# A change to a kernel

A Trainium2 kernel in raw Bass. Each change is traced through the code before it is run; then its result is given, and at the end why.

## The inputs

From the reference program:

~~~python
kernel_name = 'mk_gnn_resnorm_d2_gnn_r8_7a89f3'
~~~

The reference program's inputs, by name, type and shape:

~~~text
x: float32 [12500, 64]
src: int32 [400000]
dst: int32 [400000]
edge_attr_64: float32 [400000, 64]
L0_gnn_W_fc: float32 [128, 64]
L0_gnn_b_fc: float32 [64]
L0_gnn_W_res: float32 [64, 64]
L0_gnn_b_res: float32 [64]
L1_gnn_Wm1: float32 [64, 64]
L1_gnn_bm1: float32 [64]
L1_gnn_We1: float32 [64, 64]
L1_gnn_be1: float32 [64]
L1_gnn_Ws1: float32 [64, 64]
L1_gnn_bs1: float32 [64]
L1_gnn_Wm2: float32 [64, 64]
L1_gnn_bm2: float32 [64]
L1_gnn_We2: float32 [64, 64]
L1_gnn_be2: float32 [64]
L1_gnn_Ws2: float32 [64, 64]
L1_gnn_bs2: float32 [64]
~~~

## The kernel

This version passes the check below. Parts that the changes do not touch are left out, as marked.

~~~python
from contextlib import ExitStack
import concourse.bass as bass
from concourse import mybir
F32 = mybir.dt.float32
F16 = mybir.dt.float16
BF16 = mybir.dt.bfloat16
I32 = mybir.dt.int32
I16 = mybir.dt.int16
U8 = mybir.dt.uint8
ALU = mybir.AluOpType
ACT = mybir.ActivationFunctionType
ENG = mybir.EngineType
AX = mybir.AxisListType
P = 128
EPS = 1e-5
WD = 4
N_NODES, N_EDGES = 12500, 400000
BLOCKS = -(-N_NODES // P)
REGIONS = ((0, 1, 0), (2, 1, 1), (8, 2, 1), (30, 4, 1))
FIRST = ((8, 8), (24, 4), (32, 3), (192, 2))
END = 76
# ... lines 22 to 24 left out
    found, step = [], 0
    for n, (b, wd, k) in enumerate(REGIONS):
        end = REGIONS[n + 1][0] if n + 1 < len(REGIONS) else END
        node = b * P
# ... lines 29 to 35 left out
    found, (all_runs, _) = [], runs()
# ... lines 37 to 44 left out
    found, steps = runs()
    cols = -(-steps // P)
    first = np.full(cols * P, 1.0e6, np.float32)
    offset = np.zeros(cols * P, np.float32)
    for node, wd, windows, k, s0 in found:
# ... lines 50 to 53 left out
def gnn_program(nc, step_c, x, src, dst, edge_attr, W_fc, b_fc, W_res, b_res,
                Wm1, bm1, We1, be1, Ws1, bs1, Wm2, bm2, We2, be2, Ws2, bs2, out):
    N, D = x.shape
    E = src.shape[0]
    assert (N, E) == (N_NODES, N_EDGES)
    T = E // P
# ... lines 60 to 66 left out
    BACK = max(k for _, _, _, k, _ in RUNS)
    CG = -(-CSTEPS // P)
    HIS = BLOCKS
    WIN = HIS * WD
    HALF = HIS // 2
    G, GW = 6, 8
    GI = WITH
    SG = -(-(T + BLOCKS - 1) // P)
    SPAD = SG * P
    BESIDE = 2 * GI * G
    LISTED = 1 + 2 * GI * (G + 1)
    ADDED = LISTED + 2 * (ITERS - GI)
# ... lines 79 to 88 stand in the diff
    FAR = 1.0e6
    FAR_E = 4.0e4
    NONE = 1000.0
    BITS, WIDE = 14, 1 << 14
    MID_S, MID_B = SPAD // 2, T // 2
    LOW, VC = 64, 2 * TC + 1
    CH = 512 // VC
    CW = CG * P
    spans_of = [(s0, (REG + [(0, 0, 0, 0, CW)])[n + 1][4], wd) for n, (_, _, wd, _, s0) in enumerate(REG)]
    PIECES = 16
    HB, RING = 4, 16
    AHEAD = RING - HB + 1
    at_once = lambda wd: HB if wd == WD else 2 * HB
# ... lines 102 to 110 stand in the diff
    assert TP * TC == T and GROUPS * EG == T and BLOCKS % NB == 0
    assert 3 * CG >= 64 and 4 * CG >= BLOCKS
# ... lines 113 to 115 left out
    with ctx:
        def sb(name, shape, dt=F32):
            return ctx.enter_context(nc.sbuf_tensor(name, shape, dt))
        def sem(name):
            return ctx.enter_context(nc.semaphore(name))
        def sems(name, n):
            return [sem(f"{name}{i}") for i in range(n)]
        x_pad = nc.dram_tensor("x_pad", [NPAD, D], F32).ap()
        x1_tab = nc.dram_tensor("x1_tab", [NPAD, D], F32).ap()
        y_tab = [nc.dram_tensor(f"y_tab{w}", [NPAD, 3 * w], BF16).ap() for w in (F1, D)]
        y_tab.append(y_tab[1])
# ... lines 127 to 134 stand in the diff
        early = sb("early", [P, YW0])
        msg = sb("msg", [P, 2 * G, 3 * F1], BF16)
        abuf = sb("abuf", [P, 2, HIS * P], F16)
        union = sb("union", [P, UNION])
        code_g = sb("code_g", [P, SPAD], F16)
# ... lines 140 to 147 stand in the diff
        epst = sb("epst", [P, 1])
        twofold = sb("twofold", [P, D])
# ... lines 150 to 153 left out
        step_no = sb("step_no", [P, SG])
        sc = sb("sc", [P, 2, CG])
        small = sb("small", [P, 19, CG])
# ... lines 157 to 163 stand in the diff
        w_y0 = sb("w_y0", [P, 2, D])
        w_cat = sb("w_cat", [P, 2, 2, D])
        bme = sb("bme", [P, 2, 3, D])
        ps = ctx.enter_context(nc.psum_tensor("ps", [P, 8, 512], F32))
        af = abuf[:, :, :].rearrange("p a c -> p (a c)").bitcast(F32)
        accf = acc[:, :, :].rearrange("p b d -> p (b d)")
        easf = early[:, :]
# ... lines 171 to 179 left out
        TW, HALO = TC * P, BACK * P
# ... lines 181 to 192 left out
        same16, past16, unc16 = (halves(union, HALO + TW + k * TW // 2, TW).bitcast(F16) for k in range(3))
        high = easf[0:TP, YW - TW:YW].bitcast(I32)
# ... lines 195 to 208 stand in the diff
            return ps[:, b, 0:CH * VC].rearrange("p (g v) -> p g v", v=VC)
# ... lines 210 to 224 stand in the diff
        used = [HIS * P // 2]
# ... lines 226 to 244 left out
        scaled_a, sum_a, square_a = (per_block(norm_tile(U)) for _ in range(3))
        assert used[0] <= HIS * P // 4
# ... lines 247 to 253 stand in the diff
        s_zero = sem("s_zero")
# ... lines 255 to 258 left out
        s_pick = sem("s_pick")
# ... lines 260 to 263 left out
        s_g = sems("s_g", 3)
        s_pt = sem("s_pt")
# ... lines 266 to 276 stand in the diff
        e_out = sem("e_out")
        made = sem("made")
        stepped = sem("stepped")
        evacd = sem("evacd")
        b_used = sems("b_used", 2)
        b_red = sems("b_red", 2)
        stored = sems("stored", 2)
        a_in = [sems(f"a_in{j}_", 2) for j in range(2)]
        a_used = [sems(f"a_used{j}_", 2) for j in range(2)]
        d_red = sems("d_red", 2)
        staged = [sems(f"staged{r}_", 2) for r in range(3)]
# ... lines 288 to 290 left out
        gsum = [sems(f"gsum{r}_", 2) for r in range(3)]
# ... lines 292 to 320 left out
        sp_turn = sem("sp_turn")
# ... lines 322 to 336 left out
        block = ctx.enter_context(nc.Block())
# ... lines 338 to 358 left out
        def load(engine, frm, n, top):
            _, v = nc.values_load_multi_w_load_instructions(
# ... lines 361 to 374 stand in the diff
        def _(dve):
            V = nc.vector
            count = [0]
            def step(ins, name=None):
                count[0] += 1
                ins.then_inc(s_v, 1)
# ... lines 381 to 390 stand in the diff
            by_step = lambda t: t.rearrange("p (g e) -> p g e", e=P)
            over = lambda t, n, m=P: t.unsqueeze(2).to_broadcast([P, n, m])
            lane0 = step_no[0:TP, 0:1]
            quad, node, blast, bfirst, spans, upto, upper = (tiles[0:TP, k, :] for k in range(7))
            quad_i, blast_i, bfirst_i = (tiles[0:TP, k, :].bitcast(I32) for k in range(7, 10))
            step_q = small[:, 1, 0:SG]
# ... lines 397 to 448 left out
            step(V.scalar_tensor_tensor(srcs, high, BITS, srcs, ALU.logical_shift_left, ALU.bitwise_or), "both")
# ... lines 450 to 481 left out
            step(V.tensor_copy(pick_g[0:TP, 2 * TC:2 * TC + 1], lane0))
            step(V.memset(pick_g[0:TP, 2 * TC + 1:2 * TC + 2], 1.0))
# ... lines 484 to 500 stand in the diff
                cols = slice(b * GP, min(b * GP + GP, SG))
                n = cols.stop - cols.start
                at, lanes = g_ps(b)[:, 0:n, :], lanef[:, 0:TC].unsqueeze(1).to_broadcast([P, n, TC])
# ... lines 504 to 510 left out
            step(V.tensor_scalar(tile_n, tile_n, float(T - 1), None, ALU.min))
            step(V.tensor_copy(gidx[:, 0, 0:SG], tile_n), "g_idx")
# ... lines 513 to 530 stand in the diff
            rel, tmp = accf[:, 0:CW], tmp_c
            step(V.tensor_tensor(small[:, 3, :], small[:, 17, :], small[:, 18, :], ALU.subtract))
            step(V.tensor_tensor(by_step(tmp), lanef[:, :].unsqueeze(1).to_broadcast([P, CG, P]),
                                 over(small[:, 3, :], CG), ALU.is_lt))
            for i in range(XITER + 1):
                if i < XITER:
# ... lines 537 to 539 left out
                    V.tensor_tensor(x_rest[i % 2], x_product_ps(i % 2), yparts[0][:, x_blocks(i), 0, 0:D],
                                    ALU.subtract).then_inc(x_left, 1)
# ... lines 542 to 576 left out
            for r in range(3):
# ... lines 578 to 707 left out
                if r:
                    for first, end in ((0, GI), (GI, ITERS))[0:1 + (GI < ITERS)]:
                        with dve.Fori(0, end - first) as i:
                            for j in range(2):
                                if first == 0:
                                    g_mark(i, j)
                                dve.wait_ge(a_used[j][1], i + (first + 2 + (r - 1) * ITERS))
                                V.tensor_reduce(part_d[:, j, 0:D],
                                                ps[:, 4 + j, 0:3 * D].rearrange("p (c d) -> p d c", c=3),
                                                AX.X, ALU.add).then_inc(d_red[j], 1)
                                dve.wait_ge(d_red[j], i + (first + 2 + (r - 1) * ITERS))
                                to = feat[:, bass.ds(i * 2 + (first * 2 + B0 + j), 1), :]
                                V.tensor_tensor(to, to, part_d[:, j:j + 1, 0:D], ALU.add).then_inc(s_add[r], 1)
                                if first == 0:
                                    before = i * (2 * (G + 1)) + (1 + j * (G + 1))
                                    dve.wait_ge(s_add[r], before + 1)
# ... lines 724 to 730 stand in the diff
                            g_mark(i + GI, j)
                            g_add(i + GI, j, i * (2 * G) + (ADDED + (0 if r else G + 2) + j * G))
# ... lines 733 to 772 stand in the diff
                dve.sem_inc(round_done, 1)
# ... lines 774 to 788 left out
        jobs = [(mark["path"], [(regs, 64, P, trT)])]
        for frm, name, to, cols in ((accf, "code_l", twice_h, CG), (tmp_c, "code_l", twice_l, CG),
                                    (rel_gf, "rel_g", code_g, SG), (src_gf, "src_g", src_g, SG)):
# ... lines 792 to 797 left out
        for g0 in range(0, len(pieces), 4):
            jobs.append((mark["dst_e"], pieces[g0:g0 + 4]))
# ... lines 800 to 808 stand in the diff
                    ready, items = jobs[n]
                    pe.wait_ge(s_v, ready)
                    if n >= 4:
                        pe.wait_ge(s_pc, n - 3)
                    for c, (frm, m, k, _) in enumerate(items):
                        last = pe.transpose(ps[0:m, n % 4, c * P:c * P + k], frm, ident[0:k, 0:k])
                    last.then_inc(s_pt, 1)
# ... lines 816 to 819 left out
            last.then_inc(s_pick, 1)
            pe.wait_ge(s_v, mark["sums"])
            nc.tensor.matmul(ps[0:TP, 6, 0:1], earlier, tiles[0:TP, 5, TC - 1:TC], start=True, stop=True)
            nc.tensor.matmul(ps[:, 6, 1:2], ones_t, tiles[0:TP, 5, TC - 1:TC], start=True, stop=True).then_inc(s_pick, 1)
            pe.wait_ge(s_v, mark["in_g"])
            for g in range(SG):
                last = nc.tensor.matmul(g_ps(g // GP)[:, g % GP, :], in_g[0:TP, g * P:(g + 1) * P], pick_g[0:TP, :],
# ... lines 827 to 836 stand in the diff
                return last
# ... lines 838 to 840 left out
            pe.wait_ge(s_v, mark["path"])
# ... lines 842 to 857 left out
            for r in range(3):
# ... lines 859 to 916 left out
                if r == 0:
# ... lines 918 to 949 left out
                    dense(1, 5, 0, HIS).then_inc(b_used[1], 1)
                    pe.wait_ge(b_red[1], ITERS + 2)
                if r:
                    for first, end in ((0, GI), (GI, ITERS))[0:1 + (GI < ITERS)]:
                        with pe.Fori(0, end - first) as i:
                            for j in range(2):
                                pe.wait_ge(d_red[j], i + (first + 1 + (r - 1) * ITERS))
                                for u in range(2):
                                    pe.wait_ge(a_in[j][u], i * 16 + 16 * (first + 1 + (r - 1) * ITERS))
# ... lines 959 to 965 stand in the diff
                            g_multiply(i + GI, j)
                if r == 0:
# ... lines 968 to 989 stand in the diff
        def _(pool):
# ... lines 991 to 1027 left out
            for r in range(3):
# ... lines 1029 to 1055 left out
                def g_fetch(it, j, spread=False):
                    pool.wait_ge(staged[r][j], it + 1)
                    pool.sem_inc(claimed, 1)
                    for k in range(G):
                        if spread and k == G // 2:
                            pool.wait_ge(a_used[1 - j][0], it + (1 + (r - 1) * ITERS + j))
                            pool.sem_inc(claimed, 1)
                        s = j * G + k
                        pool.indirect_dma_start(msg[:, s, 0:3 * width_of[r]], None, y_tab[r], bass.IndirectOffsetOnAxis(
                            ap=idx[:, s:s + 1], axis=0)).then_inc(gathered[r][j], 16)
# ... lines 1066 to 1090 stand in the diff
            act.sem_inc(evacd, 3)
            def prepare(first, end):
                for n in range(first, end):
# ... lines 1094 to 1101 stand in the diff
                            if to.shape == (m, k, 2):
                                frm = frm.unsqueeze(2).to_broadcast([m, k, 2])
                            last = A.activation(to, frm, ACT.Copy)
                    last.then_inc(s_pc, 1)
            for i in range(-1, XITER + 1):
                if i < XITER - 1:
# ... lines 1108 to 1111 left out
                    A.activation(x_turned_t[h], turned_ps(h, P), ACT.Copy).then_inc(x_turned, 1)
# ... lines 1113 to 1120 left out
            for r in range(3):
# ... lines 1122 to 1171 left out
                else:
                    act.wait_ge(ready, 1)
                    for b0, blocks, wd, deeps, s0 in REG:
                        upto, pair = steps_upto(wd, deeps)
                        with act.Fori(0, blocks // 2) as i:
                            for j in range(2):
# ... lines 1178 to 1180 left out
                                act.wait_ge(b_used[j], i + (b0 // 2 + 1 + j))
                                act.sem_inc(e_turn, 1)
                                for w in range(0, WPB, 2):
                                    act.wait_ge(stepped, i * pair + (upto[j][w + 2] + s0 + AHEAD))
                                    A.activation(abuf[:, j, :].rearrange("p (h w d) -> p w h d", w=WPB, d=WD)
# ... lines 1186 to 1192 stand in the diff
                            g_stage(i + GI, j)
# ... lines 1194 to 1206 stand in the diff
                        A.activation(easf[:, n * FB * D:n * FB * D + width], ps[:, n % 4, 0:width], ACT.Copy)\
                            .then_inc(e_out, 1)
            act.wait_ge(s_fin, 5)
            A.activation(root, mu, ACT.Sqrt, bias=epst[:, :], scale=1.0 / D).then_inc(s_root, 1)
        @block.sync
        def _(sp):
            sp.dma_start(dsts[:, HALO:HALO + TW], dst.rearrange("(p c) -> p c", p=TP)).then_inc(stored[0], 16)
# ... lines 1214 to 1248 left out
                    sp.dma_start(y0_rows[:, x_blocks(i - 1), :], ycols[0][:, x_blocks(i - 1), :]).then_inc(y_st, 16)
# ... lines 1250 to 1268 stand in the diff
                else:
                    sp.wait_ge(s_v, mark["prepared"])
                rows = (x_pad, x_pad, x1_tab)[r].rearrange("(b p) d -> p b d", p=P)
                x1_rows = x1_tab.rearrange("(b p) d -> p b d", p=P)
                y_rows = y_tab[r].rearrange("(b p) c -> p b c", p=P)
                if r == 1:
                    for i in range(NITER):
                        if i >= 2:
                            sp.wait_ge(a_turn, i - 1)
                        sp.dma_start(nrows[i % 2], rows[:, blocks_of(i), :]).then_inc(n_in[i % 2], 16)
# ... lines 1279 to 1305 left out
                if r == 0:
                    for b0, blocks, _, _, _ in REG:
                        with sp.Fori(0, blocks // 2) as i:
                            for j in range(2):
                                sp.wait_ge(evacd, i * (2 * WPB) + ((b0 + j + 1) * WPB + 3))
                                sp.sem_inc(sp_turn, 1)
                                sp.dma_start(a_dram[j][bass.ds(i + b0 // 2, 1), :, :, :]
                                             .rearrange("b u p c -> p (b u) c"),
# ... lines 1314 to 1329 stand in the diff
                with sp.Fori(0, ITERS - 1) as i:
# ... lines 1331 to 1336 left out
            sp.dma_start(out[FULL * P:N, :], feat[0:REST, FULL, :]).then_inc(s_out, 16)
# ... lines 1338 to 1354 left out
        args.append(nc.dram_tensor(name, a.shape, _mybir.dt.from_np(a.dtype), kind="ExternalInput").ap())
# ... lines 1356 to 1361 left out
~~~

## The check

Each version is built for the chip and then run in the instruction-level simulator with its race detector on. The run must end, and the outputs must be finite and agree with the reference within bounds. A version can fail by a data race, a semaphore race, a deadlock, NaN or inf, wrong values, a read of memory that it has not written, or a refusal by the build. The simulator fills memory that was never written with NaN and refuses most reads of bytes that still belong to an earlier tile. The race detector takes semaphore waits and drains, with what follows from them, as order. Queue order serves between TensorE's matmuls and transposes, except in the row-tile case below; on another engine it does not order a compute instruction's write after an earlier compute instruction's read, whatever the distance. It also counts as data races, when nothing orders them, two engines on one PSUM bank and 32-partition quadrant, reads included; two matmuls from different row tiles of one tiling mode into one bank and quadrant; and two Pool instructions in which different Q7 cores both read or both write the same 16 partitions, the cores being counted from each operand's start partition. A wait on an engine's compute instruction covers its earlier compute instructions. Most reads of SBUF or PSUM bytes last written under another tensor's name are refused, padding included.

## Change 1, to the kernel above

~~~diff
--- before.py
+++ after.py
@@ -79,10 +79,17 @@
     TP, TC = 125, T // 125
     EG = 5
     GROUPS = T // EG
-    EB = 8
-    LAG = 4
-    ESTEPS = -(-(GROUPS + BLOCKS - 1) // EB) * EB
-    ES = -(-(ESTEPS + 1) // P)
+    EW = 100
+    EX = N // EW
+    CHUNK = 5
+    CHUNKS = GROUPS // CHUNK
+    TURN = CHUNK + 1
+    EOUT = 10
+    ERING = 5
+    ESTEPS = CHUNKS * TURN
+    PAIRS = TURN // 2
+    LAG = TURN
+    AHEAD_M, AHEAD_H, AHEAD_A = (ERING - 1) * PAIRS + 1, PAIRS, EOUT - LAG
     NB = 7
     NITER = BLOCKS // NB
     F1 = D + 1
@@ -102,9 +109,9 @@
     YW, YW0 = BLOCKS * 3 * D // 2, BLOCKS * 3 * F1 // 2
     RINGS = RING * (P + WIN) // 2
     UNION = max(2 * CW + RINGS, 3 * CW)
-    PATH = ES * P + P
+    PATH = P
     SETS = SPAD // G
-    STEPS = SETS * GW + ES * P
+    STEPS = SETS * GW + (CHUNKS + 1) * GW
     MORE = (SETS - 2 * GI) // 2
     BG, BC = -(-SG // 4), -(-CG // 4)
     BE = -(-TC // 4)
@@ -127,8 +134,9 @@
         a_dram = [nc.dram_tensor(f"a_dram{j}", [ITERS, 2, P, HALF * P], F16).ap() for j in range(2)]
         both_dram = nc.dram_tensor("both_dram", [E], I32).ap()
         path_dram = nc.dram_tensor("path_dram", [PATH], I16).ap()
-        steps_dram = nc.dram_tensor("steps_dram", [SPAD + ES * P], U8).ap()
-        base_dram = nc.dram_tensor("base_dram", [ES * P], F32).ap()
+        steps_dram = nc.dram_tensor("steps_dram", [SPAD], U8).ap()
+        win_dram = nc.dram_tensor("win_dram", [CHUNKS * TURN], U8).ap()
+        base_dram = nc.dram_tensor("base_dram", [GROUPS], F32).ap()
         acc_all = sb("acc", [P, 2 + BLOCKS, F1])
         acc = acc_all[:, 2:2 + BLOCKS, :]
         feat, degree = acc[:, :, 0:D], acc[:, :, D:F1]
@@ -140,8 +148,11 @@
         src_g = sb("src_g", [P, SPAD], I16)
         path = sb("path", [1, PATH], I16)
         steps = sb("steps", [1, GW + STEPS], U8)
-        base_e = sb("base_e", [P, ES * P])
-        rel_e = sb("rel_e", [P, EB, EG, 2], F16)
+        base_e = sb("base_e", [P, GROUPS])
+        base_x = sb("base_x", [P, EX])
+        xg = sb("xg", [1, EX], I32)
+        win8 = sb("win8", [P, TURN], U8)
+        rel_x = sb("rel_x", [P, ERING, EG, 2], F16)
         ident = sb("ident", [P, P])
         lane16 = sb("lane16", [P, WIN], F16)
         lanef = sb("lanef", [P, P])
@@ -157,7 +168,6 @@
         tiles = sb("tiles", [P, 10, TC + 1])
         pick_c = sb("pick_c", [P, VC], F16)
         pick_g = sb("pick_g", [P, 2 * TC + 2], F16)
-        pick_e = sb("pick_e", [P, TC // EG + 1], F16)
         gidx = sb("gidx", [P, 3, CG], I32)
         rdeg = sb("rdeg", [P, BLOCKS])
         w_in = sb("w_in", [F1, 2, D])
@@ -195,14 +205,13 @@
         first_c, in_c = accf[:, 0:CW // 2].bitcast(I16), accf[:, CW // 2:CW].bitcast(F16)
         above_c = easf[:, YW - TW:YW - TW + CW // 2].bitcast(F16)
         step_g, above_g = code_g[:, :], src_g[:, :].bitcast(F16)
-        LATE = BLOCKS * D - SPAD // 2 - ES * P
+        LATE = BLOCKS * D - SPAD // 2
         in_g = accf[:, LATE:LATE + SPAD // 2].bitcast(F16)
-        above_e, in_e = (accf[:, LATE + SPAD // 2 + k * ES * P // 2:LATE + SPAD // 2 + (k + 1) * ES * P // 2].bitcast(F16)
-                         for k in range(2))
-        assert LATE >= 2 * SG * TC + ES * (TC // EG)
+        assert LATE >= 2 * SG * TC + EX * (CHUNK + 1)
         found_c = accf[:, 0:CH * TC].rearrange("p (g c) -> p g c", c=TC)
         hit_g, lane_g = (accf[:, k * SG * TC:(k + 1) * SG * TC].rearrange("p (g c) -> p g c", c=TC) for k in range(2))
-        hit_e = accf[:, 2 * SG * TC:2 * SG * TC + ES * (TC // EG)].rearrange("p (g c) -> p g c", c=TC // EG)
+        hit_e = accf[0:TP, 2 * SG * TC:2 * SG * TC + EX * CHUNK].rearrange("p (e a) -> p e a", a=CHUNK)
+        ended_e = accf[0:TP, 2 * SG * TC + EX * CHUNK:2 * SG * TC + EX * (CHUNK + 1)]
         sums = hot_g[:, :, :].rearrange("p s c -> p (s c)").bitcast(F32)
         earlier, ones_t = sums[0:TP, 0:TP], sums[0:TP, TP:TP + P]
         def c_ps(b):
@@ -210,15 +219,26 @@
         GP = 9
         def g_ps(b):
             return ps[:, (4, 5, 7)[b], 0:GP * (2 * TC + 2)].rearrange("p (g v) -> p g v", v=2 * TC + 2)
-        e_ps = ps[:, 6, 64:64 + ES * (TC // EG + 1)].rearrange("p (g v) -> p g v", v=TC // EG + 1)
+        e_ps = ps[:, 6, 64:64 + EX]
         assert CH * VC <= 512 and GP * (2 * TC + 2) <= 512 and 2 * GP < SG <= 3 * GP and CG <= 4 * CH and CW // 2 <= TW
         dst_e = easf[:, 0:EG * GROUPS].rearrange("p (g j) -> p g j", j=EG)
         dst_rows = easf[0:TP, EG * GROUPS:EG * GROUPS + TW]
-        feats = union[:, 0:EB * EG * D].rearrange("p (s c) -> p s c", s=EB)
-        mark_e = union[:, EB * EG * D:EB * EG * (D + P // 2)].bitcast(F16).rearrange("p (s j c) -> p s j c", s=EB, c=P)
-        hot_e = union[:, EB * EG * (D + P // 2):EB * EG * (D + P // 2 + P)].rearrange("p (s j c) -> p s j c", s=EB, c=P)
-        sums_e = af[:, :].rearrange("p (b c) -> p b c", c=P)
-        assert EB * EG * (D + P // 2 + P) <= UNION and EG * GROUPS + TW <= YW0 and HIS == BLOCKS
+        GD = EG * D
+        rel_all = easf[:, EG * GROUPS:2 * EG * GROUPS].bitcast(F16).rearrange("p (g j u) -> p g j u", j=EG, u=2)
+        M0 = EG * GROUPS + TW
+        mark_e = easf[:, M0:M0 + TURN * EG * EW // 2].bitcast(F16).rearrange("p (s j c) -> p s j c", j=EG, c=EW)
+        X0 = M0 + TURN * EG * EW // 2
+        feat_x = easf[:, X0:X0 + ERING * GD].rearrange("p (s c) -> p s c", c=GD)
+        feats = union[:, 0:ERING * CHUNK * GD].rearrange("p (s c) -> p s c", c=GD)
+        H0 = ERING * CHUNK * GD
+        hot_e = union[:, H0:H0 + EOUT * EG * EW].rearrange("p (s j c) -> p s j c", j=EG, c=EW)
+        blocks_e = af[:, :].rearrange("p (b c) -> p b c", c=P)
+        sums_e = af[:, 0:N].rearrange("p (w c) -> p w c", c=EW)
+        assert H0 + EOUT * EG * EW <= UNION and X0 + ERING * GD <= YW0 and HIS == BLOCKS
+        assert EX * EW == N and EX == CHUNKS == TP and ERING * TURN % EOUT == 0 and CHUNKS % ERING == 0 and EX <= 128
+        def e_slot(n, rows=slice(0, P)):
+            s = n % EOUT
+            return ps[rows, s % 8, s // 8 * 256:s // 8 * 256 + EW]
         FB = 512 // D
         FOLDS = -(-BLOCKS // FB)
         U, XT = NB * D, NB * P
@@ -247,7 +267,6 @@
         regs = smallf[:, 11 * CG:11 * CG + 64]
         trT = sb("trT", [64, P], I16)[:, :]
         trB = sb("trB", [64, P], U8)[:, :]
-        trF = sb("trF", [64, P])[:, :]
         mu, root, rstd = (smallf[:, k * CG:k * CG + BLOCKS] for k in (0, 4, 8))
         s_const = sem("s_const")
         s_v = sem("s_v")
@@ -266,11 +285,13 @@
         s_pc = sem("s_pc")
         s_path = sem("s_path")
         s_path_in = sem("s_path_in")
-        e_in = sems("e_in", EB)
-        e_rel = sems("e_rel", EB)
-        e_mark = sems("e_mark", EB // 2)
-        e_hot = sems("e_hot", EB // 2)
-        e_mm = sems("e_mm", EB)
+        e_in = sems("e_in", ERING)
+        e_xin = sems("e_xin", ERING)
+        e_rel = sem("e_rel")
+        e_rx = sem("e_rx")
+        e_mark = sem("e_mark")
+        e_hot = sem("e_hot")
+        e_mm = sem("e_mm")
         e_add = sem("e_add")
         e_zero = sem("e_zero")
         e_fold = sem("e_fold")
@@ -361,14 +382,26 @@
                 path[0:1, bass.ds(frm, n)], engines=(engine,), min_val=0, max_val=top,
                 skip_runtime_bounds_check_because="clamped to this range when the path was made")
             return v
-        def load_blocks(frm, n):
+        def load_words(frm, n):
             words = steps[0:1, :].bitcast(I32)
             _, packed = nc.values_load_multi_w_load_instructions(
-                words[0:1, bass.ds(frm, n // 4)], engines=(ENG.DVE,), min_val=0,
-                max_val=(BLOCKS - 1) * 0x01010101,
-                skip_runtime_bounds_check_because="four block numbers, each clamped when the path was made")
+                words[0:1, bass.ds(frm, n)], engines=(ENG.DVE,), min_val=0,
+                max_val=127 * 0x01010101,
+                skip_runtime_bounds_check_because="four numbers, each clamped when the list was made")
+            return packed
+        def load_blocks(frm, n):
             return [nc.s_assert_within(b, 0, BLOCKS - 1, skip_runtime_bounds_check_because="one of the four block numbers")
-                    for v in packed for b in (v & 0x7F, (v >> 8) & 0x7F, (v >> 16) & 0x7F, v >> 24)]
+                    for v in load_words(frm, n // 4)
+                    for b in (v & 0x7F, (v >> 8) & 0x7F, (v >> 16) & 0x7F, v >> 24)]
+        def load_windows(row):
+            lo, hi = load_words(row * (GW // 4) + (GW + SETS * GW) // 4, GW // 4)
+            return [nc.s_assert_within(w, 0, EX - 1, skip_runtime_bounds_check_because="one of the packed window numbers")
+                    for w in (lo & 0x7F, (lo >> 8) & 0x7F, (lo >> 16) & 0x7F, lo >> 24, hi & 0x7F, hi >> 8)]
+        def load_extra(engine, frm, n):
+            _, v = nc.values_load_multi_w_load_instructions(
+                xg[0:1, bass.ds(frm, n)], engines=(engine,), min_val=0, max_val=GROUPS - 1,
+                skip_runtime_bounds_check_because="clamped to this range when it was made")
+            return v
         def flat(v):
             return v.rearrange("p b d -> p (b d)")
         @block.vector
@@ -381,10 +414,10 @@
                 dve.wait_ge(s_v, count[0])
                 if name:
                     mark[name] = count[0]
-            V.memset(steps[0:1, 0:GW + SETS * GW], 0).then_inc(s_zero, 1)
+            V.memset(steps[0:1, :], 0).then_inc(s_zero, 1)
             V.memset(w_cat[:, :, :, :], 0.0).then_inc(s_zero, 1)
             V.memset(w_y0[:, :, :], 0.0).then_inc(s_zero, 1)
-            dve.sem_inc(e_add, EB)
+            dve.sem_inc(e_add, AHEAD_A)
             for free in [*d_red, *b_red, *(y for z in gred for y in z), *s_add]:
                 dve.sem_inc(free, 1)
             dve.wait_ge(s_const, CONSTS)
@@ -484,17 +517,18 @@
             step(V.tensor_scalar(above_g[0:TP, :], step_g[0:TP, :], upto[:, TC - 1:TC], None, ALU.is_ge))
             step(V.tensor_scalar(in_g[0:TP, :], step_g[0:TP, :], upper[:, 2:3], None, ALU.is_ge))
             step(V.tensor_tensor(in_g[0:TP, :], in_g[0:TP, :], above_g[0:TP, :], ALU.subtract), "in_g")
-            GE = TC // EG
-            step(V.tensor_scalar(upper[:, 3:4], lane0, float(GE), -float(MID_S + 1), ALU.mult, ALU.add))
-            step(V.scalar_tensor_tensor(quad[:, 0:GE + 1], lanef[0:TP, 0:GE + 1], upper[:, 3:4],
-                                        blast[:, 0:TC + 1:EG],
-                                        ALU.add, ALU.add))
-            step(V.tensor_copy(pick_e[0:TP, 0:GE], quad[:, 1:GE + 1]))
-            step(V.tensor_copy(pick_e[0:TP, GE:GE + 1], lane0))
-            step(V.tensor_tensor(upper[:, 1:2], quad[:, GE:GE + 1], upper[:, 0:1], ALU.add))
-            step(V.tensor_scalar(above_e[0:TP, :], step_g[0:TP, 0:ES * P], upper[:, 1:2], None, ALU.is_gt))
-            step(V.tensor_scalar(in_e[0:TP, :], step_g[0:TP, 0:ES * P], quad[:, 0:1], None, ALU.is_gt))
-            step(V.tensor_tensor(in_e[0:TP, :], in_e[0:TP, :], above_e[0:TP, :], ALU.subtract), "in_e")
+            lastw, lastw_i, base_w = quad[:, 0:CHUNK], quad_i[:, 0:CHUNK], node[:, 0:CHUNK]
+            step(V.tensor_single_scalar(lastw_i, ends[:, EG:TC + 1:EG], 2, op=ALU.arith_shift_right))
+            step(V.tensor_copy(lastw, lastw_i))
+            step(V.tensor_scalar(lastw_i, lastw, 5243.0, None, ALU.mult))
+            step(V.tensor_single_scalar(lastw_i, lastw_i, 17, op=ALU.arith_shift_right))
+            step(V.tensor_copy(lastw, lastw_i))
+            step(V.tensor_tensor(hit_e, lastw.unsqueeze(1).to_broadcast([TP, EX, CHUNK]),
+                                 lanef[0:TP, 0:EX].unsqueeze(2).to_broadcast([TP, EX, CHUNK]), ALU.is_le))
+            step(V.tensor_reduce(ended_e, hit_e, AX.X, ALU.add), "in_e")
+            step(V.tensor_scalar(base_w, lastw, float(EW), None, ALU.mult))
+            step(V.tensor_copy(win8[0:TP, 0:CHUNK], lastw))
+            step(V.tensor_copy(win8[0:TP, CHUNK:TURN], lane0), "win8")
             tile_n, blk_n, past_n, base_n, hit_n = (small[:, k, 0:SG] for k in range(7, 12))
             dve.wait_ge(s_pick, 3)
             for b in range(3):
@@ -513,18 +547,12 @@
             step(V.scalar_tensor_tensor(blk_n, blk_n, -float(MID_B), step_no[:, :], ALU.add, ALU.add))
             step(V.tensor_scalar(blk_n, blk_n, float(BLOCKS - 1), 0.0, ALU.min, ALU.max))
             step(V.scalar_tensor_tensor(base_n, blk_n, float(P), past_n, ALU.mult, ALU.add))
-            e_left, e_grp, e_blk, e_base, e_hit = (small[:, k, 0:ES] for k in (2, 3, 4, 5, 12))
             dve.wait_ge(s_pick, 4)
-            step(V.tensor_tensor(hit_e, e_ps[:, :, 0:GE], over(step_q[:, 0:ES], ES, GE), ALU.is_lt))
-            step(V.tensor_reduce(e_hit, hit_e, AX.X, ALU.add))
-            step(V.scalar_tensor_tensor(e_left, e_ps[:, :, GE], float(GE), e_hit, ALU.mult, ALU.add))
-            step(V.tensor_scalar(e_grp, e_left, float(GROUPS - 1), None, ALU.min))
-            step(V.tensor_tensor(e_blk, step_no[:, 0:ES], e_left, ALU.subtract))
-            step(V.tensor_scalar(e_blk, e_blk, float(BLOCKS - 1), None, ALU.min))
-            step(V.tensor_scalar(e_base, e_left, float(GROUPS), -FAR_E, ALU.is_ge, ALU.mult))
-            step(V.scalar_tensor_tensor(e_base, e_blk, float(P), e_base, ALU.mult, ALU.add))
+            step(V.tensor_scalar(xg[0:1, :], e_ps[0:1, :], float(GROUPS - 1), None, ALU.min))
+            step(V.tensor_scalar(base_x[:, :], e_ps, float(GROUPS), -FAR_E, ALU.is_ge, ALU.mult))
+            step(V.scalar_tensor_tensor(base_x[:, :], lanef[:, 0:EX], float(EW), base_x[:, :], ALU.mult, ALU.add))
             step(V.memset(regs, 0.0))
-            for frm, to in ((blk_n, 0), (e_grp, 32), (e_blk, 40), (e_base, 48), (n_more, 56)):
+            for frm, to in ((blk_n, 0), (n_more, 56)):
                 step(V.tensor_copy(regs[:, to:to + frm.shape[-1]], frm), "path")
             step(V.memset(yparts[0][:, :, :, D:F1], 0.0))
             step(V.memset(yparts[0][:, :, 0, D:F1], 1.0))
@@ -724,7 +752,7 @@
                                     g_add(i, j, before + 1)
                                 else:
                                     dve.wait_ge(s_add[r], i * 2 + (LISTED + j + 1))
-                more = load(ENG.DVE, PATH - P, 1, MORE)[0]
+                more = load(ENG.DVE, 0, 1, MORE)[0]
                 with dve.If(more > 0):
                     with dve.Fori(0, more) as i:
                         for j in range(2):
@@ -733,40 +761,53 @@
                 dve.sem_inc(round_done, 1)
                 if r:
                     continue
-                step(V.memset(sums_e[:, 0:HALF, :], 0.0))
+                step(V.memset(blocks_e[:, 0:HALF, :], 0.0))
                 dve.wait_ge(s_lde, 16)
                 step(V.tensor_copy(dst_rows, dst_rows.bitcast(I32)), "dst_e")
                 dve.wait_ge(s_pc, 1 + 2 * BG + 2 * BC + BE)
                 step(V.tensor_tensor(twofold[:, :], ident[:, 0:D], ident[:, D:P], ALU.add))
+                pairs_e = lambda rels, w: rels.unsqueeze(2).to_broadcast([P, w * EG, EW // 2, 2])
+                def e_marks(slot, rels, w):
+                    lanes = lane16[:, 0:EW].rearrange("p (c u) -> p c u", u=2).unsqueeze(1).to_broadcast([P, w * EG, EW // 2, 2])
+                    return V.tensor_tensor(mark_e[:, slot:slot + w, :, :].rearrange("p s j (c u) -> p (s j) c u", u=2),
+                                           lanes, pairs_e(rels.rearrange("p s j u -> p (s j) u"), w), ALU.is_equal)
+                def e_sum(window, n):
+                    to = flat(sums_e[:, bass.ds(window, 1), :])
+                    V.tensor_tensor(to, to, e_slot(n), ALU.add).then_inc(e_add, 1)
+                step(V.tensor_tensor(rel_all[:, 0:GROUPS // 2, :, :],
+                                     dst_e[:, 0:GROUPS // 2, :].unsqueeze(3).to_broadcast([P, GROUPS // 2, EG, 2]),
+                                     base_e[:, 0:GROUPS // 2].unsqueeze(2).unsqueeze(3).to_broadcast([P, GROUPS // 2, EG, 2]),
+                                     ALU.subtract))
                 dve.wait_ge(e_zero, 1)
-                for free in [*e_mark, *e_hot]:
-                    dve.sem_inc(free, 1)
-                step(V.memset(ps[:, EB - LAG:EB, 0:P], 0.0), "zeros_e")
-                with dve.Fori(0, ESTEPS // EB) as i:
-                    bs = load_blocks(i * (EB // 4) + (SETS * GW + GW - LAG) // 4, EB)
-                    for h in range(EB):
-                        if h % 2 == 0:
-                            dve.wait_ge(e_hot[h // 2], i + 1)
-                        dve.wait_ge(e_rel[h], i + 1)
-                        marks = V.tensor_tensor(mark_e[:, h, :, :].rearrange("p j (c u) -> p j c u", u=2),
-                                                lane16[:, 0:P].rearrange("p (c u) -> p c u", u=2).unsqueeze(1)
-                                                .to_broadcast([P, EG, P // 2, 2]),
-                                                rel_e[:, h, :, :].unsqueeze(2).to_broadcast([P, EG, P // 2, 2]),
-                                                ALU.is_equal)
-                        if h % 2:
-                            marks.then_inc(e_mark[h // 2], 1)
-                        b = (h - LAG) % EB
-                        dve.wait_ge(e_mm[b], i + (2 if h >= LAG else 1))
-                        dve.wait_ge(e_add, i * EB + (h + EB))
-                        to = flat(sums_e[:, bass.ds(bs[h], 1), :])
-                        V.tensor_tensor(to, to, ps[:, b, 0:P], ALU.add).then_inc(e_add, 1)
-                last = load_blocks((SETS * GW + ESTEPS + GW - LAG) // 4, LAG)
-                for k in range(LAG):
-                    dve.wait_ge(e_mm[EB - LAG + k], ESTEPS // EB + 1)
-                    dve.wait_ge(e_add, ESTEPS + k + EB)
-                    to = flat(sums_e[:, bass.ds(last[k], 1), :])
-                    V.tensor_tensor(to, to, ps[:, EB - LAG + k, 0:P], ALU.add).then_inc(e_add, 1)
-                dve.wait_ge(e_add, ESTEPS + LAG + EB)
+                dve.sem_inc(e_mark, AHEAD_M)
+                dve.sem_inc(e_hot, AHEAD_H)
+                step(V.memset(ps[:, 0:2, 256:256 + EW], 0.0))
+                step(V.memset(ps[:, EOUT - LAG:8, 0:EW], 0.0), "zeros_e")
+                dve.wait_ge(e_rel, 1)
+                with dve.Fori(0, CHUNKS // ERING) as i:
+                    for k in range(ERING):
+                        for m in range(0, TURN, 2):
+                            n, pair = k * TURN + m, k * PAIRS + m // 2
+                            dve.wait_ge(e_hot, i * (ERING * PAIRS) + (pair + 1))
+                            if m + 2 < TURN:
+                                e_marks(m, rel_all[:, bass.ds(i * (ERING * CHUNK) + (k * CHUNK + m), 2), :, :], 2)\
+                                    .then_inc(e_mark, 1)
+                            else:
+                                e_marks(m, rel_all[:, bass.ds(i * (ERING * CHUNK) + (k * CHUNK + m), 1), :, :], 1)
+                                dve.wait_ge(e_rx, i * ERING + (k + 1))
+                                e_marks(m + 1, rel_x[:, k:k + 1, :, :], 1).then_inc(e_mark, 1)
+                            if m == 0:
+                                ws = load_windows(i * ERING + k)
+                            for o in range(2):
+                                dve.wait_ge(e_mm, i * (ERING * TURN) + (n + o + EOUT - LAG + 1))
+                                dve.wait_ge(e_add, i * (ERING * TURN) + (n + o + AHEAD_A))
+                                e_sum(ws[m + o], n + o - LAG)
+                ws = load_windows(CHUNKS)
+                for m in range(LAG):
+                    dve.wait_ge(e_mm, ESTEPS + m + EOUT - LAG + 1)
+                    dve.wait_ge(e_add, ESTEPS + m + AHEAD_A)
+                    e_sum(ws[m], ESTEPS + m - LAG)
+                dve.wait_ge(e_add, ESTEPS + LAG + AHEAD_A)
                 step(V.tensor_scalar(rdeg[:, :], acc[:, :, D], 1.0, None, ALU.max))
                 step(V.reciprocal(rdeg[:, :], rdeg[:, :]))
                 dve.wait_ge(e_out, FOLDS)
@@ -800,9 +841,10 @@
         assert len(jobs) == 1 + 2 * BG + 2 * BC + BE
         @block.tensor
         def _(pe):
-            for free in [*e_mm, *b_used, *(y for z in a_used for y in z), *(y for z in gsum for y in z)]:
+            for free in [*b_used, *(y for z in a_used for y in z), *(y for z in gsum for y in z)]:
                 pe.sem_inc(free, 1)
             pe.sem_inc(stepped, AHEAD)
+            pe.sem_inc(e_mm, EOUT)
             pe.wait_ge(s_const, CONSTS)
             def prepare(first, end):
                 for n in range(first, end):
@@ -827,10 +869,7 @@
                                         start=True, stop=True)
             last.then_inc(s_pick, 1)
             pe.wait_ge(s_v, mark["in_e"])
-            for g in range(ES):
-                last = nc.tensor.matmul(e_ps[:, g, :], in_e[0:TP, g * P:(g + 1) * P], pick_e[0:TP, :],
-                                        start=True, stop=True)
-            last.then_inc(s_pick, 1)
+            nc.tensor.matmul(e_ps, ones_t, ended_e, start=True, stop=True).then_inc(s_pick, 1)
             def turn(rows, h, width):
                 for b in range(NB):
                     last = pe.transpose(turned_ps(h, width)[:, b * P:(b + 1) * P], rows[:, b, :], ident[:, :])
@@ -959,7 +998,7 @@
                                     dense(j, 4 + j, u * HALF, (u + 1) * HALF).then_inc(a_used[j][u], 1)
                                 if first == 0:
                                     g_multiply(i, j)
-                more = load(ENG.PE, PATH - P, 1, MORE)[0]
+                more = load(ENG.PE, 0, 1, MORE)[0]
                 with pe.If(more > 0):
                     with pe.Fori(0, more) as i:
                         for j in range(2):
@@ -968,22 +1007,28 @@
                     prepare(len(jobs) - BE, len(jobs))
                     pe.wait_ge(s_pc, len(jobs))
                     pe.wait_ge(s_v, mark["zeros_e"])
-                    with pe.Fori(0, ESTEPS // EB) as i:
-                        for h in range(EB):
-                            pe.wait_ge(e_in[h], i * 16 + 16)
-                            pe.wait_ge(e_hot[h // 2], i + 2)
-                            pe.wait_ge(e_add, i * EB + (h + LAG + 1))
-                            for j in range(EG):
-                                half = (j + h) % 2 * D
-                                last = nc.tensor.matmul(ps[half:half + D, h, 0:P], feats[:, h, j * D:(j + 1) * D],
-                                                        hot_e[:, h, j, :], start=j < 2, stop=j >= EG - 2)
-                            last.then_inc(e_mm[h], 1)
-                    pe.wait_ge(e_add, ESTEPS + LAG + EB)
+                    with pe.Fori(0, CHUNKS // ERING) as i:
+                        for k in range(ERING):
+                            pe.wait_ge(e_in[k], i * 16 + 16)
+                            for m in range(TURN):
+                                n = k * TURN + m
+                                if m == CHUNK:
+                                    pe.wait_ge(e_xin[k], i * 16 + 16)
+                                rows = feat_x[:, k, :] if m == CHUNK else feats[:, k * CHUNK + m, :]
+                                if m % 2 == 0:
+                                    pe.wait_ge(e_hot, i * (ERING * PAIRS) + (n // 2 + 1 + AHEAD_H))
+                                pe.wait_ge(e_add, i * (ERING * TURN) + (n + 1))
+                                for j in range(EG):
+                                    half = (j + m) % 2 * D
+                                    last = nc.tensor.matmul(e_slot(n, slice(half, half + D)), rows[:, j * D:(j + 1) * D],
+                                                            hot_e[:, n % EOUT, j, :], start=j < 2, stop=j >= EG - 2)
+                                last.then_inc(e_mm, 1)
+                    pe.wait_ge(e_add, ESTEPS + LAG + AHEAD_A)
                     for n in range(FOLDS):
                         if n >= 4:
                             pe.wait_ge(e_out, n - 3)
                         for c in range(min(FB, BLOCKS - n * FB)):
-                            last = nc.tensor.matmul(ps[:, n % 4, c * D:(c + 1) * D], sums_e[:, n * FB + c, :], twofold[:, :],
+                            last = nc.tensor.matmul(ps[:, n % 4, c * D:(c + 1) * D], blocks_e[:, n * FB + c, :], twofold[:, :],
                                                     start=True, stop=True)
                         last.then_inc(e_fold, 1)
         @block.gpsimd
@@ -1066,25 +1111,31 @@
                 with pool.Fori(0, GI) as i:
                     for j in range(2):
                         g_fetch(i, j, r > 0)
-                more = load(ENG.Pool, PATH - P, 1, MORE)[0]
+                more = load(ENG.Pool, 0, 1, MORE)[0]
                 with pool.If(more > 0):
                     with pool.Fori(0, more) as i:
                         for j in range(2):
                             g_fetch(i + GI, j)
                 if r == 0:
                     pool.wait_ge(round_done, 1)
-                    pool.memset(sums_e[:, HALF:HIS, :], 0.0).then_inc(e_zero, 1)
+                    pool.memset(blocks_e[:, HALF:HIS, :], 0.0).then_inc(e_zero, 1)
+                    pool.wait_ge(s_pc, len(jobs))
+                    left = GROUPS - GROUPS // 2
+                    nc.gpsimd.tensor_tensor(rel_all[:, GROUPS // 2:GROUPS, :, :],
+                                            dst_e[:, GROUPS // 2:GROUPS, :].unsqueeze(3).to_broadcast([P, left, EG, 2]),
+                                            base_e[:, GROUPS // 2:GROUPS].unsqueeze(2).unsqueeze(3)
+                                            .to_broadcast([P, left, EG, 2]), ALU.subtract).then_inc(e_rel, 1)
                     pool.wait_ge(s_v, mark["zeros_e"])
-                    with pool.Fori(0, ESTEPS // EB) as i:
-                        grp = load(ENG.Pool, i * EB, EB, GROUPS - 1)
-                        for h in range(EB):
-                            pool.wait_ge(e_mark[h // 2], i + 1)
-                            nc.gpsimd.tensor_tensor(rel_e[:, h, :, :],
-                                                    flat(dst_e[:, bass.ds(grp[h], 1), :]).unsqueeze(2)
+                    with pool.Fori(0, CHUNKS // ERING) as i:
+                        grp = load_extra(ENG.Pool, i * ERING, ERING)
+                        for k in range(ERING):
+                            pool.wait_ge(e_mark, i * (ERING * PAIRS) + (k * PAIRS + 1))
+                            nc.gpsimd.tensor_tensor(rel_x[:, k, :, :],
+                                                    flat(dst_e[:, bass.ds(grp[k], 1), :]).unsqueeze(2)
                                                     .to_broadcast([P, EG, 2]),
-                                                    base_e[:, bass.ds(i * EB + h, 1)].unsqueeze(2)
+                                                    base_x[:, bass.ds(i * ERING + k, 1)].unsqueeze(2)
                                                     .to_broadcast([P, EG, 2]),
-                                                    ALU.subtract).then_inc(e_rel[h], 1)
+                                                    ALU.subtract).then_inc(e_rx, 1)
         @block.scalar
         def _(act):
             A = nc.scalar
@@ -1094,8 +1145,7 @@
                     act.wait_ge(s_pt, n + 1)
                     if n == 0:
                         A.activation(trT, ps[0:64, 0, 0:P], ACT.Copy)
-                        A.activation(trB, ps[0:64, 0, 0:P], ACT.Copy)
-                        last = A.activation(trF, ps[0:64, 0, 0:P], ACT.Copy)
+                        last = A.activation(trB, ps[0:64, 0, 0:P], ACT.Copy)
                     else:
                         for c, (_, m, k, to) in enumerate(jobs[n][1]):
                             frm = ps[0:m, n % 4, c * P:c * P + k]
@@ -1186,7 +1236,7 @@
                                                  [:, w:w + 2, :, :],
                                                  ps[:, w % 4:w % 4 + 2, 0:WIN].rearrange("p w (h d) -> p w h d", d=WD),
                                                  ACT.Copy).then_inc(evacd, 2)
-                more = load(ENG.Activation, PATH - P, 1, MORE)[0]
+                more = load(ENG.Activation, 0, 1, MORE)[0]
                 with act.If(more > 0):
                     with act.Fori(0, more) as i:
                         for j in range(2):
@@ -1194,13 +1244,14 @@
                 if r == 0:
                     prepare(len(jobs) - BE, len(jobs))
                     act.wait_ge(s_v, mark["zeros_e"])
-                    with act.Fori(0, ESTEPS // EB) as i:
-                        for h in range(0, EB, 2):
-                            act.wait_ge(e_mark[h // 2], i + 2)
-                            act.wait_ge(e_mm[h], i + 1)
-                            act.wait_ge(e_mm[h + 1], i + 1)
-                            A.activation(hot_e[:, h:h + 2, :, :], mark_e[:, h:h + 2, :, :], ACT.Copy)\
-                                .then_inc(e_hot[h // 2], 1)
+                    with act.Fori(0, CHUNKS // ERING) as i:
+                        for k in range(ERING):
+                            for m in range(0, TURN, 2):
+                                n, pair = k * TURN + m, k * PAIRS + m // 2
+                                act.wait_ge(e_mark, i * (ERING * PAIRS) + (pair + 1 + AHEAD_M))
+                                act.wait_ge(e_mm, i * (ERING * TURN) + (n + 2))
+                                A.activation(hot_e[:, n % EOUT:n % EOUT + 2, :, :], mark_e[:, m:m + 2, :, :], ACT.Copy)\
+                                    .then_inc(e_hot, 1)
                     for n in range(FOLDS):
                         act.wait_ge(e_fold, n + 1)
                         width = min(FB, BLOCKS - n * FB) * D
@@ -1250,19 +1301,17 @@
             sp.wait_ge(x_low, XITER)
             sp.dma_start(y0_rows[:, x_blocks(XITER - 1), :], ycols[0][:, x_blocks(XITER - 1), :]).then_inc(y_st, 16)
             sp.wait_ge(s_pc, 1)
-            for frm, to, cols in ((0, 0, SG), (40, SPAD, ES)):
-                sp.dma_start(steps_dram[to:to + cols * P].rearrange("(g p) -> g p", p=P), trB[frm:frm + cols, :])\
-                  .then_inc(s_path, 16)
-            for frm, to, cols in ((32, 0, ES), (56, PATH - P, 1)):
-                sp.dma_start(path_dram[to:to + cols * P].rearrange("(g p) -> g p", p=P), trT[frm:frm + cols, :])\
-                  .then_inc(s_path, 16)
-            sp.dma_start(base_dram.rearrange("(g p) -> g p", p=P), trF[48:48 + ES, :]).then_inc(s_path, 16)
-            sp.wait_ge(s_path, 80)
+            sp.dma_start(steps_dram.rearrange("(g p) -> g p", p=P), trB[0:SG, :]).then_inc(s_path, 16)
+            sp.dma_start(path_dram.rearrange("(g p) -> g p", p=P), trT[56:57, :]).then_inc(s_path, 16)
+            sp.dma_start(win_dram.rearrange("(p c) -> p c", p=TP), win8[0:TP, :]).then_inc(s_path, 16)
+            sp.dma_start(base_dram.rearrange("(p c) -> p c", p=TP), tiles[0:TP, 1, 0:CHUNK]).then_inc(s_path, 16)
+            sp.wait_ge(s_path, 64)
             sp.dma_start(path[:, :], row(path_dram)).then_inc(s_path_in, 16)
             sp.dma_start(steps[:, GW:GW + SETS * GW].rearrange("a (s e) -> a s e", e=GW)[:, :, 0:G],
                          row(steps_dram[0:SETS * G]).rearrange("a (s e) -> a s e", e=G)).then_inc(s_path_in, 16)
-            sp.dma_start(steps[:, GW + SETS * GW:GW + STEPS], row(steps_dram[SPAD:SPAD + ES * P])).then_inc(s_path_in, 16)
-            sp.dma_start(base_e[:, :], row(base_dram).to_broadcast([P, ES * P])).then_inc(s_path_in, 16)
+            sp.dma_start(steps[:, GW + SETS * GW + GW:GW + STEPS].rearrange("a (r e) -> a r e", e=GW)[:, :, 0:TURN],
+                         row(win_dram).rearrange("a (r e) -> a r e", e=TURN)).then_inc(s_path_in, 16)
+            sp.dma_start(base_e[:, :], row(base_dram).to_broadcast([P, GROUPS])).then_inc(s_path_in, 16)
             for r in range(3):
                 if r:
                     sp.wait_ge(round_done, r + 1)
@@ -1314,16 +1363,25 @@
                                              abuf[:, j, :].rearrange("p (u c) -> p u c", u=2)).then_inc(stored[j], 16)
                     sp.wait_ge(round_done, 1)
                     sp.dma_start(dst_rows.bitcast(I32), dst.rearrange("(p c) -> p c", p=TP)).then_inc(s_lde, 16)
-                    sp.wait_ge(s_path_in, 64)
-                    sp.wait_ge(s_pc, len(jobs))
-                    ea = edge_attr.rearrange("(g p j) d -> g p (j d)", p=P, j=EG)
-                    with sp.Fori(0, ESTEPS // EB) as i:
-                        grp = load(ENG.SP, i * EB, EB, GROUPS - 1)
-                        for h in range(EB):
-                            sp.wait_ge(e_mm[h], i + 1)
+                    ea_c = edge_attr.rearrange("(c g p j) d -> c p g (j d)", g=CHUNK, p=P, j=EG)
+                    ea_g = edge_attr.rearrange("(g p j) d -> g p (j d)", p=P, j=EG)
+                    grp = load_extra(ENG.SP, 0, ERING)
+                    for k in range(ERING):
+                        sp.dma_start(feats[:, k * CHUNK:(k + 1) * CHUNK, :], ea_c[k]).then_inc(e_in[k], 16)
+                        sp.dma_start(feat_x[:, k, :], ea_g[bass.ds(grp[k], 1), :, :].rearrange("g p c -> (g p) c"))\
+                          .then_inc(e_xin[k], 16)
+                    with sp.Fori(0, CHUNKS // ERING - 1) as i:
+                        grp = load_extra(ENG.SP, i * ERING + ERING, ERING)
+                        for k in range(ERING):
+                            sp.wait_ge(e_mm, i * (ERING * TURN) + (k * TURN + EOUT + CHUNK))
                             sp.sem_inc(sp_turn, 1)
-                            sp.dma_start(feats[:, h, :], ea[bass.ds(grp[h], 1), :, :].rearrange("g p c -> (g p) c"))\
-                              .then_inc(e_in[h], 16)
+                            sp.dma_start(feats[:, k * CHUNK:(k + 1) * CHUNK, :],
+                                         ea_c[bass.ds(i * ERING + (k + ERING), 1), :, :, :].rearrange("c p g d -> (c p) g d"))\
+                              .then_inc(e_in[k], 16)
+                            sp.wait_ge(e_mm, i * (ERING * TURN) + (k * TURN + EOUT + TURN))
+                            sp.sem_inc(sp_turn, 1)
+                            sp.dma_start(feat_x[:, k, :], ea_g[bass.ds(grp[k], 1), :, :].rearrange("g p c -> (g p) c"))\
+                              .then_inc(e_xin[k], 16)
                     continue
                 for j, u in ((0, 1), (1, 0), (1, 1)):
                     a_load(0, j, u)
~~~

### Trace

1. The diff in order.
   - Constants: EW=100, EX=125, CHUNK=5, CHUNKS=125, TURN=6, EOUT=10, ERING=5, PAIRS=3, LAG=6, AHEAD_M=13, AHEAD_H=3, AHEAD_A=4, ESTEPS=750.
   - DRAM and SBUF: `win_dram`, `base_x`, `xg`, `win8`, `rel_x` are new; `pick_e`, `trF`, `rel_e` go.
   - Views: `in_g`, `hit_e`, `ended_e` in `accf`; `rel_all`, `mark_e`, `feat_x` in `easf`; `feats`, `hot_e` in `union`; `e_slot` puts ten slots in eight banks.
   - Semaphores: single counters `e_rel`, `e_rx`, `e_mark`, `e_hot`, `e_mm`; per-slot `e_in`, `e_xin`.
   - DVE preparation: last windows, `xg`, `base_x`. The edge loop is rewritten on DVE, PE, Pool, ACT and SP.
   - SP: new DMAs for the lists; the waits `s_path_in, 64` and `s_pc, len(jobs)` are dropped.

2. Space. T=3125, GROUPS=625, TW=3200. `base_e` loses 572 B, `path` 1536 B, `trF` 512 B and `rel_e` to `rel_x` 60 B. `base_x` and `xg` add 500 B each, `steps` 240 B. The total shrinks. In `early`, M0=6325, X0=7825 and the end is 9425 (with D=64), under YW0=9555. `union` needs 13000 words; UNION rests on CG, whose defining lines are left out, so that assert cannot be checked here.

3. Does the integer division by 100 hold? `ends >> 2` is at most 3124, and 3124·5243 = 16,379,132 is below 2^24, so the fp32 product is exact. 5243/131072 exceeds 0.04 by about 9e-7, which adds under 0.003, far less than 1/25. The quotient is right.

4. Is every edge counted once? Group g is marked against its last window. Window e's extra step uses the first group whose last window exceeds e, the count of `lastw <= e`. A group spanning several windows is the extra of each earlier one. With count 625, `base_x` is e·100−40000, so rel stays at 27,600 or above, matches no lane and fits fp16. The values agree.

5. Window list. `steps` is zeroed whole. The DMA starts at byte GW+SETS·GW+GW and covers 125 rows of 8, with six bytes written in each. Row 0 is zeros, row c+1 is chunk c. `load_windows(i * ERING + k)` therefore yields the previous chunk's windows, as LAG=6 requires. `hi >> 8` is valid because bytes 6 and 7 are zero. `s_path` counts four DMAs, 64; `s_path_in` still reaches 64.

6. The new sum matmul: `ones_t` is [125,128], `ended_e` [125,125], both fp32, output bank 6 columns 64 to 188. DVE next reads banks 4, 5, 7 after `s_pick, 3`, and bank 6 only after `s_pick, 4`. No bank is shared there. Left-out lines hold the earlier life of `ends` and `hot_g`.

7. `rel_all` covers words 3125 to 6250 and overlaps `dst_rows`. Can it be overwritten before PE has transposed it? DVE waits `s_pc, 1 + 2 * BG + 2 * BC + BE` and Pool waits `s_pc, len(jobs)`, the same count, and each job's copy follows its transposes. Both halves are safe. DVE's half is complete by the next `step` wait, Pool's by `e_rel, 1`.

8. Rings of inputs. SP refills `feats` for chunk c+5 at `e_mm` ≥ 6c+15, which is 6c+5 turns after the initial 10: all five main turns of c. `feat_x` waits for one more. `rel_x` for chunk c waits `e_mark` ≥ 3c+1, hence 3c−12 pairs, the last being 3c−13, the reader of chunk c−5. ACT's pair at turn n waits `e_mm` ≥ n+2, turns through n−9, freeing both `hot_e` slots. DVE's marks for pair p wait for copy p−3. These rings close.

9. DVE accumulation. Add q handles turn q−6. It waits `e_mm` ≥ q+5, so turns 0 to q−6 are done, and `e_add` ≥ q+4, so all earlier adds are done. Adds 0 to 5 read slots 4 to 9, which are zeroed in banks 4 to 7 and in columns 256 to 355 of banks 0 and 1. The data dependencies hold.

10. Banks. `ps[rows, s % 8, s // 8 * 256:...]` puts slots 0 and 8 in bank 0, slots 1 and 9 in bank 1. Can PE write one while DVE reads the other? First direction: PE turn 8 (slot 8) against the read of turn 0 (add 6). PE turn 8 waits `e_hot` ≥ 8, five copies, pairs 0 to 4. ACT's copy of pair 4 waits for DVE's marks of pair 4, which DVE issues after add 7, and a wait covers earlier instructions. That direction is ordered.

11. Second direction: PE turn 10 (slot 0, bank 0) against the read of turn 8 (slot 8, bank 0), which is add 14.
    - PE turn 10 waits `e_add` ≥ 11: seven adds, 0 to 6. It waits `e_hot` ≥ 9: six copies, through pair 5, whose marks precede add 10. Neither reaches add 14.
    - DVE add 14 waits `e_mm` ≥ 19: nine turns, 0 to 8. Turn 10 is not included.
    - Before add 14 DVE waits for the marks of pair 7, `e_hot` ≥ 8, five copies, pairs 0 to 4. Copy 4 waits `e_mm` ≥ 10, already met initially. `e_rx` adds nothing about turn 10.

    So after turn 8 ends, PE may go through turn 9 into turn 10 while DVE reads turn 8. Add 14 and turn 10 have no order either way.

12. Does a different address or quadrant excuse it? The columns are 256 to 355 and 0 to 99, but the Trainium skill's PSUM page states that two engines on one bank and quadrant collide even at disjoint columns. DVE reads all 128 partitions, and turn 10 writes both 64-partition halves. Turn 11 (slot 1) against turn 9 (slot 9, add 15) repeats it in bank 1: PE's wait covers adds through 7 and add 15 waits only for turn 9. It recurs every ten turns.

13. The tail waits `e_add, ESTEPS + LAG + AHEAD_A` before the folds, so bank reuse there is ordered. `sums_e` uses 12500 of 12544 words.

14. Weighing. Arithmetic, lists and input rings hold as printed. The fault is the missing order on banks 0 and 1, first at turn 10 against add 14. PE may in practice take long enough over turn 9 to hide the overlap, yet no semaphore orders the pair. The forecast is a report of a PSUM bank data race; the unseen CG and left-out lifetimes remain lesser risks.

Verdict before the run: it fails with a data race (chance of passing: 30 in 100).

### Result

The version failed with a data race.

~~~text
PsumBankConflict: PSUM bank conflict (core 0): DVE READ(ps) and the earlier PE WRITE(ps) both use PSUM bank 0, partitions 0-31, and nothing orders them: the earlier instruction is PE instruction #13514 and engine DVE is only synchronized with PE instructions through #13509.
Prior Instruction I-8873 :  PE Matmult out=[dt.float32@ps_set:[[4096, 64], [1, 100]]] in=[dt.float32@union_set+8400:[[13056, 128], [1, 100]], dt.float32@union_set+256:[[13056, 128], [1, 64]]] start_tensor_calc=False stop_tensor_calc=True tile_size=(128, 64) tile_position=(0, 0)  update:S[e_mm]++1
Current Instruction I-3420 : DVE TensorTensor out=[dt.float32@abuf_set:R[DVE_tmp_3427][[12544, 128], [1, 100]]] in=[dt.float32@abuf_set:R[DVE_tmp_3427][[12544, 128], [1, 100]], dt.float32@ps_set+256:[[4096, 128], [1, 100]]] op=AluOpType.add  update:S[e_add]++1
~~~

## Trying a fix

Step 11 found it. The DVE read at `ps_set+256` is slot 8 and the PE write is slot 0, whose `union_set+8400` is `hot_e` slot 0, `j` = 4; likely add 4 against turn 0. The loop's adds of slots 8 and 9 must wait two turns longer.

~~~diff
--- before.py
+++ after.py
@@ -800,5 +800,6 @@
                                 ws = load_windows(i * ERING + k)
                             for o in range(2):
-                                dve.wait_ge(e_mm, i * (ERING * TURN) + (n + o + EOUT - LAG + 1))
+                                beside = EOUT - 8 if (n + o - LAG) % EOUT >= 8 else 0
+                                dve.wait_ge(e_mm, i * (ERING * TURN) + (n + o + EOUT - LAG + 1 + beside))
                                 dve.wait_ge(e_add, i * (ERING * TURN) + (n + o + AHEAD_A))
                                 e_sum(ws[m + o], n + o - LAG)
~~~

Add t+4 now follows turn t, and add t+5 follows turn t+1, for t a multiple of 10. Turn t needs only marks issued before add t and adds through t-4, so no cycle closes. Turns t+8 and t+9 already follow those adds' predecessors on their banks, as step 10 shows, and the tail has no later turn. No space changes. Left-out list waits and buffer lifetimes remain the main risk. Chance of passing: 77 in 100.

The patched version passed the check.

The pass confirms that the added wait orders banks 0 and 1; the patched version was not run on a chip. It cures the fault. The cause's "must wait two turns longer" is one choice: PE could wait for the adds, or each slot could have its own bank, which takes a ring of at most eight slots and other constants to fit it. Given up is the overlap of those adds with the two turns after the one they read: add q still handles turn q-6, but now waits for turns through q-4. The tail needs no change, since no turn 750 exists.

## Why change 1 failed

The Trainium skill's PSUM page decides the case: two engines on one bank and 32-partition quadrant collide even at disjoint columns, with status 1004 and wrong reads. A chip is harmed whenever the two overlap in time (not run). Before the change `ps[:, b, 0:P]` and `ps[half:half + D, h, 0:P]` gave each slot its own bank, so the waits that ordered a slot's reuse ordered its bank too.

The trace in hindsight. Steps 10 to 12 decided it: two slots share a bank, the waits protect a slot, and disjoint columns excuse nothing. The pair of turn 10 and add 14 is truly unordered, but it is not the first.

Step 14 is false in "first at turn 10 against add 14". Add 4 already reads zeroed slot 8. Its wait for `e_mm` ≥ 9 is met by the initial 10, so it requires no turn, and turn 0's wait for `e_add` ≥ 1 is met by the initial 4. Step 9 had noted that adds 0 to 5 read slots 4 to 9, yet that start was not tested against the banks. Turn 10 would read `feats` row 9, while the message's feature operand lies in row 0.

Step 2 left the `UNION` assert open. The message's row of 13056 words covers the 13000 needed. Step 6 left earlier lifetimes to omitted lines, and the pass of the patched version shows no fault there.

To carry over. When a PSUM ring gets more slots than banks, check each pair of slots that shares a bank and a 32-partition quadrant for order between the accesses of different engines, here the TensorE write and the VectorE read, from the first trip on, including reads of pre-zeroed slots that pre-incremented semaphores let through.
